# A change to a kernel

A Trainium2 kernel in raw Bass. Each change is traced through the code before it is run; then its result is given, and at the end why.

## The inputs

The reference program's inputs, by name, type and shape:

~~~text
x: float32 [16, 128, 256]
ctx_1024: float32 [16, 128, 256]
mask_Bx1xS2_ik1: int32 [16, 1, 128]
L0_ffn_in_proj_w: float32 [4, 768, 256]
L0_ffn_in_proj_b: float32 [4, 768]
L0_ffn_out_proj_w: float32 [4, 256, 256]
L0_ffn_out_proj_b: float32 [4, 256]
L0_ffn_ln1_w: float32 [4, 256]
L0_ffn_ln1_b: float32 [4, 256]
L0_ffn_lin1_w: float32 [4, 1024, 256]
L0_ffn_lin1_b: float32 [4, 1024]
L0_ffn_lin2_w: float32 [4, 256, 1024]
L0_ffn_lin2_b: float32 [4, 256]
L0_ffn_ln2_w: float32 [4, 256]
L0_ffn_ln2_b: float32 [4, 256]
L0_ffn_gate_w: float32 [4, 256]
L0_ffn_gate_b: float32 [4]
L1_xattn_Wq: float32 [256, 256]
L1_xattn_bq: float32 [256]
L1_xattn_Wk: float32 [256, 256]
L1_xattn_bk: float32 [256]
L1_xattn_Wv: float32 [256, 256]
L1_xattn_bv: float32 [256]
L1_xattn_Wo: float32 [256, 256]
L1_xattn_bo: float32 [256]
L1_ffn_index_b: int32 [512]
L1_ffn_index_t: int32 [512]
L1_ffn_sw1: float32 [128, 256]
L1_ffn_sb1: float32 [128]
L1_ffn_sw2: float32 [128, 256]
L1_ffn_sb2: float32 [128]
L1_ffn_sw3: float32 [256, 128]
L1_ffn_sb3: float32 [256]
L1_ffn_s_ln_g: float32 [128]
L1_ffn_s_ln_b: float32 [128]
L1_ffn_sg_w: float32 [1, 256]
L1_ffn_sg_b: float32 [1]
L1_ffn_eg_w: float32 [8, 256]
L1_ffn_eg_b: float32 [8]
L1_ffn_exp_bias: float32 [8]
L1_ffn_ew1: float32 [8, 128, 256]
L1_ffn_eb1: float32 [8, 128]
L1_ffn_ew2: float32 [8, 128, 256]
L1_ffn_eb2: float32 [8, 128]
L1_ffn_ew3: float32 [8, 256, 128]
L1_ffn_eb3: float32 [8, 256]
L1_ffn_sel_ln_g: float32 [128]
L1_ffn_sel_ln_b: float32 [128]
~~~

## The kernel

This version passes the check below. Parts that the changes do not touch are left out, as marked.

~~~python
import concourse.bass as bass
from concourse import mybir
from contextlib import ExitStack
B, S, D = 16, 128, 256
KC = D // 128
H, HD = 16, 16
E, TOPK = 4, 2
DFF = 1024
FC = DFF // 128
EM, HM, M = 8, 128, 512
MT = M // 128
UNITS = B * TOPK
# ... lines 13 to 19 left out
W_ALL = E * W_EXP
WCH = W_ALL // B
# ... lines 22 to 37 left out
K_ALL = K_ROW + E * 128
def encoder_kernel(nc, x_d, ctx_d, mask_d, w_d, wc_d, vec_d, vc_d, b1_d, gw_d, gb_d, tw_d, tvec_d, tg_d, tb_d,
                   ib_d, it_d, ibr_d, itr_d, cst_d, kst_d, pos_d, out, comb_d):
# ... lines 41 to 46 left out
    with stack:
        def sb(name, shape, dt=f32):
            return stack.enter_context(nc.sbuf_tensor(name, shape, dt))
        ps = stack.enter_context(nc.psum_tensor("ps", [128, 8, 512], f32))
# ... lines 51 to 56 left out
        identb = sb("identb", [128, 128], bf16)
        kst = sb("kst", [128, K_ALL], bf16)
# ... lines 59 to 100 left out
        stage = sb("stage", [128, 2, WCH])
        kraw = vec[:, 0:K_ALL]
# ... lines 103 to 106 left out
        stage_b = stage[:, :, :].rearrange("p a w -> p (a w)").bitcast(bf16)
        wc_hi, wc_lo = stage_b[:, 0:W_CAUS], stage_b[:, W_CAUS:2 * W_CAUS]
        vc = stage[:, :, :].rearrange("p a w -> p (a w)")[:, W_CAUS:W_CAUS + 4 * D]
# ... lines 110 to 120 left out
        (x_in0, x_in1, ctx_in00, ctx_in01, ctx_in10, ctx_in11, cst_in, kst_in, mask_in, w_in0, w_in1, vec_in, b1_in, gw_in, wc_in, vc_in,
         tvec_in) = (sem(n) for n in (
             "x_in0", "x_in1", "ctx_in00", "ctx_in01", "ctx_in10", "ctx_in11", "cst_in", "kst_in", "mask_in", "w_in0", "w_in1", "vec_in", "b1_in",
             "gw_in", "wc_in", "vc_in", "tvec_in"))
        ctx_in = ((ctx_in00, ctx_in01), (ctx_in10, ctx_in11))
        cst_ready, ones_ready, vones_ready, b1_zero, b1_hi, b1_ready, w_hi_ready, w_lo_ready, wc_hi_ready, wc_ready = (
            sem(n) for n in ("cst_ready", "ones_ready", "vones_ready", "b1_zero", "b1_hi", "b1_ready", "w_hi_ready",
# ... lines 128 to 142 left out
        (res1, l1_stats, l1_var, l1_veps, l1_rstd, l1_xn, l1_g, x1_ready, x1b_ready) = (
            sem(n) for n in ("res1", "l1_stats", "l1_var", "l1_veps", "l1_rstd", "l1_xn", "l1_g", "x1_ready",
                             "x1b_ready"))
# ... lines 146 to 152 left out
        s_stats, s_var, s_veps, s_rstd, s_y, s_yT, s_yhi, s_ysplit, s_h, s_hb, s_e, s_e1, s_r, s_a = (
# ... lines 154 to 164 left out
        C1, D1 = UNITS + 1, B + 1
# ... lines 166 to 172 left out
        dg = stage[:, 0, 0:9 * MT * (EM + 1)].rearrange("p (k t e) -> p k t e", k=9, t=MT)
# ... lines 174 to 187 left out
        att = ps[:, 0:4, :].rearrange("p g (s k) -> p g s k", k=128)
        selb = kst[:, K_SEL:K_SEL + 512].rearrange("p (s k) -> p s k", k=128)
        causb = kst[:, K_CS:K_CS + 256].rearrange("p (s k) -> p s k", k=128)
        halves = cst[:, C_HALF:C_HALF + 1]
        def head(g, c, s):
            return 8 * c + 2 * g + s
        b1f = [v[0:E, :, :].rearrange("p h k -> p (h k)"), qk[0:E, :]]
        ya, ta, tb2, tg2 = (y, y2), (t1, o), (t2, ybo[:, 0, :]), (x1, x1b)
        ctx_a = ((ctxb[:, 0, :], ctxb[:, 1, :]), (ctxc[:, :], ybo[:, 1, :]))
        PAIRS = B // 2
        yca_hi, yca_lo = (ycT_hi, hh), (ycT_lo, hl)
        block = stack.enter_context(nc.Block())
        @block.sync
        def _(sp):
            sp.dma_start(x[:, 0:2 * D], x_d[:, 0:2 * D]).then_inc(x_in0, 16)
            sp.dma_start(cst[:, :], cst_d).then_inc(cst_in, 16)
            sp.dma_start(ctx_a[0][0], ctx_d[:, 0:D]).then_inc(ctx_in[0][0], 16)
            sp.dma_start(ctx_a[0][1], ctx_d[:, D:2 * D]).then_inc(ctx_in[0][1], 16)
            sp.dma_start(kraw, kst_d).then_inc(kst_in, 16)
            sp.dma_start(mask_i, mask_d.broadcast_to([128, B * S])).then_inc(mask_in, 16)
            sp.dma_start(stage[:, 0, :], w_d[:, 0:WCH]).then_inc(w_in0, 16)
            sp.dma_start(stage[:, 1, :], w_d[:, WCH:2 * WCH]).then_inc(w_in1, 16)
            sp.dma_start(x[:, 2 * D:], x_d[:, 2 * D:]).then_inc(x_in1, 16)
            sp.dma_start(ctx_a[1][0], ctx_d[:, 2 * D:3 * D]).then_inc(ctx_in[1][0], 16)
            sp.dma_start(ctx_a[1][1], ctx_d[:, 3 * D:4 * D]).then_inc(ctx_in[1][1], 16)
            sp.dma_start(idx_i[:, 0, :], ib_d).then_inc(idx_in, 16)
            sp.dma_start(idx_i[:, 1, :], it_d).then_inc(idx_in, 16)
            sp.dma_start(gw[:, :, :], gw_d).then_inc(gw_in, 16)
            sp.dma_start(gate_b[:, :], gb_d.broadcast_to([128, E])).then_inc(gw_in, 16)
            for half in range(2):
                sp.dma_start(b1f[half], b1_d[:, 512 * half:512 * half + 512]).then_inc(b1_in, 16)
            sp.wait_ge(cst_ready, 1)
            for e in range(E):
                sp.dma_start(vec[:, e * V_EXP:(e + 1) * V_EXP],
                             vec_d[:, e * V_EXP:(e + 1) * V_EXP].broadcast_to([128, V_EXP])).then_inc(vec_in, 16)
            def next_of_pair(i, parity, with_ctx):
                for j in range(2):
                    sp.wait_ge(w_lo_ready, i * 2 + (j + 1))
                    sp.dma_start(stage[:, j, :], w_d[:, ds(i * (2 * WCH) + (2 + j) * WCH, WCH)]).then_inc(
                        w_in1 if j else w_in0, 16)
# ... lines 228 to 231 left out
            with sp.Fori(0, PAIRS // 2 - 1) as p:
                next_of_pair(p * 2, 0, True)
                next_of_pair(p * 2 + 1, 1, True)
            next_of_pair(PAIRS - 2, 0, False)
# ... lines 236 to 259 left out
            def put_tokens(b):
                sp.wait_ge(s_y, b + C1)
                sp.dma_start(comb_d[ds(b * S, S), 0:D], x[:, ds(b * D, D)]).then_inc(s_comb, 16)
                sp.dma_start(comb_d[ds(b * S, S), D:2 * D], t1[:, :]).then_inc(s_comb, 16)
            def put_shared(b):
                sp.wait_ge(s_sum, b + C1)
# ... lines 266 to 273 left out
            with sp.Fori(1, B // 2 - 2) as j:
# ... lines 275 to 293 left out
            sp.wait_ge(d_out, 16 * MT)
        @block.tensor
        def _(pe):
            mm = nc.tensor.matmul
            def transposed(src, bank, c0, n):
                for j in range(n):
                    last = nc.tensor.transpose(ps[:, bank, c0 + 128 * j:c0 + 128 * (j + 1)], src(j), ident)
                return last
            def split_products(dst, lhs_hi, lhs_lo, rhs_hi, rhs_lo, chunks, first=True, final=True):
                for j in range(chunks):
                    mm(dst, lhs_hi(j), rhs_hi(j), start=(first and j == 0), stop=False)
                    mm(dst, lhs_lo(j), rhs_hi(j), start=False, stop=False)
                    last = mm(dst, lhs_hi(j), rhs_lo(j), start=False, stop=(final and j == chunks - 1))
                return last
            pe.wait_ge(cst_ready, 1)
            pe.wait_ge(ones_ready, 1)
            def gate_means(i):
                for j in range(2):
                    pe.wait_ge(a_g, i * 2 + (j + 1))
                    for c in range(KC):
                        last = mm(ps[:, 4 * j + 3, c:c + 1], tg2[j][:, 128 * c:128 * c + 128], ones[:, 0:1],
                                  start=True, stop=True)
                    last.then_inc(a_gm, 1)
            def pair(i, parity, gate, turn):
                n = [i * 2 + (j + 1) for j in range(2)]
                ctx = ctx_a[parity]
                for j in range(2):
                    pe.wait_ge(a_q, n[j])
                    pe.wait_ge(ctx_in[parity][j], turn * 16)
                    transposed(lambda c: ya[j][:, 128 * c:128 * c + 128], 4 * j, 0, KC)
                    transposed(lambda c: ctx[j][:, 128 * c:128 * c + 128], 4 * j, 256, KC).then_inc(a_T, 1)
                for j in range(2):
                    pe.wait_ge(a_split, n[j])
                    split_products(ps[:, 4 * j + 1, 0:128], lambda c: yca_hi[j][:, c, :], lambda c: yca_lo[j][:, c, :],
                                   lambda c: yca_hi[j][:, KC + c, :], lambda c: yca_lo[j][:, KC + c, :],
                                   KC).then_inc(a_s, 1)
                if gate is not None:
                    gate_means(gate)
                for j in range(2):
                    pe.wait_ge(a_p, n[j])
                    transposed(lambda c: ta[j][:, 0:128], 4 * j + 2, 0, 1).then_inc(a_pT, 1)
                for j in range(2):
                    pe.wait_ge(a_pTs, n[j])
                    if gate is not None:
                        pe.wait_ge(a_gmean, gate * 2 + (j + 1))
                    mm(ps[:, 4 * j + 3, 0:D], h[:, 512 + 128 * j:640 + 128 * j], ctx[j],
                       start=True, stop=True).then_inc(a_pv, 1)
            pair(0, 0, None, 1)
            with pe.Fori(0, PAIRS // 2 - 1) as p:
                pair(p * 2 + 1, 1, p * 2, p + 1)
                pair(p * 2 + 2, 0, p * 2 + 1, p + 2)
            pair(PAIRS - 1, 1, PAIRS - 2, PAIRS // 2)
            gate_means(PAIRS - 1)
            pe.wait_ge(g_prod, 1)
            for c in range(KC):
# ... lines 349 to 354 stand in the diff
                if with_ctx:
                    pe.wait_ge(c_ctx, (k - (B - 1)) * 16)
                    last = transposed(lambda c: ctxc[:, 128 * c:128 * c + 128], bank, 256, KC)
                last.then_inc(yT_psum, 1)
            def w_of(base, wh, wl, off, stride, width):
                return (lambda c: wh[:, ds(base + off + c * stride, width)],
                        lambda c: wl[:, ds(base + off + c * stride, width)])
            def yT(src):
                return (lambda c: ycT_hi[:, src + c, :]), (lambda c: ycT_lo[:, src + c, :])
            PROJ_QKV, PROJ_CAUSAL = 12, 18
            def projection(n, k, base, i):
                if i == 0:
                    pe.wait_ge(yT_ready, k + 1)
                j, part = i // 3, i % 3
                if base is None:
                    kind, c = j // KC, j % KC
                    src = c if kind == 0 else KC + c
                    dst = ps[:, 5, 0:D] if kind == 2 else ps[:, 4, D * kind:D * kind + D]
                    off, width, wh, wl = W_QKV + kind * D + c * 3 * D, D, wc_hi, wc_lo
                else:
                    kind, c = (0 if j < KC else 2), j % KC
                    src = c
                    dst = ps[:, 5, 0:D] if kind == 2 else ps[:, 4, :]
                    off, width, wh, wl = base + (W_QKV + kind * D + c * 3 * D), (D if kind == 2 else 2 * D), w_hi, w_lo
                if kind == 2 and c == 0 and part == 0 and (not isinstance(n, int) or n > 1):
                    pe.wait_ge(res1, n - 1)
                lhs = (ycT_hi, ycT_lo, ycT_hi)[part][:, src, :]
                rhs = (wh, wh, wl)[part][:, ds(off, width)]
                ins = mm(dst, lhs, rhs, start=(c == 0 and part == 0), stop=(c == KC - 1 and part == 2))
                if c == KC - 1 and part == 2 and kind != 0:
                    ins.then_inc(v_psum if kind == 2 else qk_psum, 1)
                elif c == KC - 1 and part == 2 and base is not None:
                    ins.then_inc(qk_psum, 1)
# ... lines 388 to 390 left out
            def scores(n, causal):
                pe.wait_ge(qkT_hi, n + 1)
                if causal:
                    for g in range(4):
                        mm(ps[:, g, :], identb[:, :], causb[:, 0:1, :].broadcast_to([128, 4, 128]),
                           start=True, stop=False)
                for c in range(KC):
                    for g in range(4):
                        r = slice(32 * g, 32 * g + 32)
                        last = mm(att[:, g, 2 * c:2 * c + 2, :], qh[r, c, :], khm[r, c, :, :],
                                  start=not causal, stop=(not causal or c == KC - 1))
                last.then_inc(s_psum, 1)
            def shift_transpose(n):
                pe.wait_ge(m_split, n + 1)
                nc.tensor.transpose(ps[:, 4, 0:64].bitcast(bf16),
                                    mtile[:, :, :, :].rearrange("p r a h -> p (r a h)"), identb[:, :]).then_inc(mT_psum, 1)
            def scores_T(n, causal, beside=lambda slot: None):
                pe.wait_ge(qk_split, n + 1)
                pe.wait_ge(mT_sb, n + 1)
                if causal:
                    for g in range(4):
                        mm(ps[:, g, :], identb[:, :], causb[:, 1:2, :].broadcast_to([128, 4, 128]),
                           start=True, stop=False)
                for c in range(KC):
                    for s in range(2):
                        terms = ((khm, qh), (khm, ql), (klm, qh), (None, None))
                        for k, (kt, qt) in enumerate(terms):
                            for g in range(4):
# ... lines 419 to 422 left out
                                last = mm(att[:, g, 2 * c + s, :], lhs, rhs, start=(not causal and k == 0), stop=stop)
# ... lines 424 to 426 left out
            def values(n, bank):
                pe.wait_ge(v_sb, n + 1)
                for g in range(4):
# ... lines 430 to 433 left out
                    for c in range(KC):
                        for s in range(2):
                            hd = head(g, c, s)
                            a, j = hd // 4, hd % 4
                            last = mm(ps[32 * j:32 * j + 32, bank, 128 * a:128 * a + 128], v[:, hd, :],
                                      pT[:, 4 * g + 2 * c + s, :], start=True, stop=True)
                last.then_inc(oT_psum, 1)
            def o_rows(n, bank):
                pe.wait_ge(oT_sb, n + 1)
                transposed(lambda a: oT[:, a, :], bank, 0, 4).then_inc(o_row, 1)
# ... lines 444 to 453 left out
            def x1_transposes(n):
                pe.wait_ge(x1_ready, n + 1)
                transposed(lambda c: x1[:, 128 * c:128 * c + 128], 6, 0, KC).then_inc(x1T_psum, 1)
            def hidden(n, half, base, e):
                if half == 0:
                    pe.wait_ge(x1T_hi, n + 1)
                    if not isinstance(n, int) or n > 0:
# ... lines 461 to 464 left out
                mm(dst, kst[0:64, ds(e * 128 + K_ROW, 128)], b1hl[:, 512 * half:512 * half + 512],
                   start=True, stop=False)
                for c in range(KC):
                    mm(dst, xh[:, c, :], w(w_hi, c), start=False, stop=False)
                    mm(dst, xh[:, c, :], w(w_lo, c), start=False, stop=False)
                if half == 0:
                    pe.wait_ge(x1T_split, n + 1)
                for c in range(KC):
                    last = mm(dst, xl[:, c, :], w(w_hi, c), start=False, stop=(c == KC - 1))
# ... lines 474 to 478 left out
            def second(n, j0, j1, base):
# ... lines 480 to 483 left out
                last = split_products(ps[:, 7, 0:D], lambda j: hh[:, j0 + j, :], lambda j: hl[:, j0 + j, :],
                                      lambda j: w_hi[:, ds(base + (W_L2 + (j0 + j) * D), D)],
                                      lambda j: w_lo[:, ds(base + (W_L2 + (j0 + j) * D), D)],
                                      j1 - j0, first=(j0 == 0), final=(j1 == FC))
                if j1 == FC:
                    last.then_inc(ff_psum, 1)
            def expert(u):
                return pe.value_load(chosen[0:1, ds(u, 1)], min_val=0, max_val=E - 1)
            def weights_of(u):
                e = expert(u)
                return e * W_EXP, e
# ... lines 495 to 515 stand in the diff
                bn = w(n) and w(n)[0]
                values(n, 0)
                qk_transposes(m)
                if f is not None:
                    hidden(f, 1, *wf)
                o_rows(n, 1)
                if f is not None:
                    hidden_T(f, 0)
                    hidden_T(f, 1)
                if next_k is not None:
                    pe.wait_ge(qk_split, m + 1)
                    prep(next_k, next_ctx)
                o_transposes(n, m)
                scores(m, bm is None)
                if f is not None:
                    second(f, 0, 4, wf[0])
                out_proj(n, bn)
                if f is not None:
# ... lines 534 to 540 stand in the diff
            pe.wait_ge(b1_ready, 2)
            pe.wait_ge(vones_ready, 2)
            def places(us):
                known = {}
                def w(u):
                    for i, x in enumerate(us):
                        if x is u:
                            if i not in known:
                                known[i] = weights_of(u)
                            return known[i]
                    return None
# ... lines 552 to 555 left out
            for i in range(PROJ_QKV):
                projection(0, 0, w(0)[0], i)
# ... lines 558 to 562 left out
            with pe.Fori(1, B - 1) as b:
# ... lines 564 to 573 left out
            def sh_transposes(f):
                pe.wait_ge(s_y, f + C1)
                transposed(lambda c: t1[:, 128 * c:128 * c + 128], 7, 0, KC).then_inc(s_yT, 1)
            def sh_hidden(f):
                pe.wait_ge(s_ysplit, f + C1)
                split_products(ps[:, 7, 256:256 + 2 * HM], lambda c: xh[:, c, :], lambda c: xl[:, c, :],
                               *w_of(0, w_hi, w_lo, T_S12, 2 * HM, 2 * HM), KC).then_inc(s_h, 1)
            def sh_z(g):
                pe.wait_ge(s_z, g + C1)
                transposed(lambda c: h[:, 512:512 + HM], 6, 256, 1).then_inc(s_zT, 1)
            def sh_out(g):
                pe.wait_ge(s_zsplit, g + C1)
                split_products(ps[:, 6, 0:D], lambda c: hh[:, 0, :], lambda c: hl[:, 0, :],
                               *w_of(0, w_hi, w_lo, T_S3, D, D), 1).then_inc(s_o, 1)
            def block_c(b, parts, first_weights=False):
                n = b + UNITS
# ... lines 590 to 595 stand in the diff
                    sh_transposes(b - 1)
                if "next" in parts:
                    for i in range(12, PROJ_CAUSAL):
                        projection(n + 1, b + (B + 1), None, i)
                if "att" in parts:
                    if "sh2" in parts and not (isinstance(b, int) and b == 2):
                        pe.wait_ge(s_sh, b + (C1 - 3))
                    values(n, 6)
                if "next" in parts:
                    qk_transposes(n + 1)
                if "sh1" in parts:
                    if first_weights:
                        pe.wait_ge(tw_lo, 2)
                        pe.wait_ge(tw_hi, 2)
                    sh_hidden(b - 1)
                if "att" in parts:
                    o_rows(n, 6)
                if "next" in parts:
                    scores(n + 1, True)
# ... lines 615 to 620 stand in the diff
                    sh_z(b - 2)
                if "att" in parts:
                    out_proj(n, None)
                if "sh2" in parts:
                    sh_out(b - 2)
# ... lines 626 to 632 stand in the diff
            block_c(B - 2, ("att", "next", "sh1", "sh2"))
            block_c(B - 1, ("att", "sh1", "sh2"))
            block_c(B, ("sh1", "sh2"))
            block_c(B + 1, ("sh2",))
            pe.wait_ge(tw_lo, B)
            pe.wait_ge(tw_hi, B)
            pe.wait_ge(d_gather, 16 * MT)
            for t in range(MT):
                last = transposed(lambda c: comb[:, t * 3 * D + D + 128 * c:t * 3 * D + D + 128 * c + 128], 4 + t // 2,
                                  256 * (t % 2), KC)
# ... lines 643 to 656 left out
            def choice(t):
                if t > 0:
                    pe.wait_ge(d_ohb, D1 + t - 1)
                for e in range(EM):
                    last = mm(ps[:, 6 + e // 4, 128 * (e % 4):128 * (e % 4) + 128],
                              identb[0:EM, e:e + 1].broadcast_to([EM, 128]), ohTb[:, 128 * t:128 * t + 128],
                              start=True, stop=True)
                last.then_inc(d_bc, 1)
            def chosen_products(dst, bias, t, masked, chunks, w0, stride):
                mm(dst, ohT[:, 128 * t:128 * t + 128], bias, start=True, stop=False)
                for e in range(EM):
                    for c in range(chunks):
                        w = slice(w0 + c * stride + D * e, w0 + c * stride + D * e + D)
                        mm(dst, masked[:, e, c, :], w_hi[:, w], start=False, stop=False)
                        mm(dst, masked[:, e, chunks + c, :], w_hi[:, w], start=False, stop=False)
                        last = mm(dst, masked[:, e, c, :], w_lo[:, w], start=False, stop=(e == EM - 1 and c == chunks - 1))
# ... lines 673 to 685 left out
                                0).then_inc(d_o, 1)
            assert MT == 4
            for step, t in ((choice, 0), (choice, 1), (chosen_hidden, 0), (choice, 2), (chosen_hidden, 1), (choice, 3),
                            (chosen_z, 0), (chosen_hidden, 2), (chosen_out, 0), (chosen_z, 1), (chosen_hidden, 3),
                            (chosen_out, 1), (chosen_z, 2), (chosen_out, 2), (chosen_z, 3), (chosen_out, 3)):
                step(t)
        @block.scalar
        def _(act):
            A = nc.scalar.activation
            def copy(dst, src):
                return nc.scalar.copy(dst, src)
            act.wait_ge(cst_in, 16)
            copy(identb[:, :], ident)
            act.wait_ge(kst_in, 16)
            copy(kst[:, :], kraw).then_inc(cst_ready, 1)
            with act.Fori(0, B // 2) as i:
                n = [i * 2 + (j + 1) for j in range(2)]
                for j in range(2):
                    act.wait_ge(a_T, n[j])
                    copy(yca_hi[j][:, 0:4, :], ps[:, 4 * j, :].rearrange("p (c k) -> p c k", k=128)).then_inc(a_hi, 1)
                act.wait_ge(w_in0, i * 16 + 16)
                copy(w_hi[:, ds(i * (2 * WCH), WCH)], stage[:, 0, :]).then_inc(w_hi_ready, 1)
                for j in range(2):
                    act.wait_ge(a_bias, n[j])
                    A(ta[j][:, 0:128], ta[j][:, 128:256], ACT.Exp, bias=mx[:, 8 * j + 1:8 * j + 2], scale=SCALE_A,
                      accum_out=mx[:, 8 * j + 2:8 * j + 3]).then_inc(a_p, 1)
                for j in range(2):
                    act.wait_ge(a_pT, n[j])
                    copy(h[:, 512 + 128 * j:640 + 128 * j], ps[:, 4 * j + 2, 0:128]).then_inc(a_pTs, 1)
                act.wait_ge(w_in1, i * 16 + 16)
                copy(w_hi[:, ds(i * (2 * WCH) + WCH, WCH)], stage[:, 1, :]).then_inc(w_hi_ready, 1)
            act.wait_ge(b1_zero, 1)
            act.wait_ge(b1_in, 32)
            copy(b1hl[0:E, 0:512], b1f[0])
            copy(b1hl[0:E, 512:1024], b1f[1]).then_inc(b1_hi, 1)
            act.wait_ge(wc_in, 16)
            act.wait_ge(w_lo_ready, B)
            copy(wc_hi, wc_raw).then_inc(wc_hi_ready, 1)
            act.wait_ge(g_dve, 2)
            A(gl[:, 2, :], gl[:, 1, :], ACT.Exp).then_inc(g_exp, 1)
            def prep(k, n, bank=4):
                act.wait_ge(yT_psum, k + 1)
                copy(ycT_hi[:, 0:n, :], ps[:, bank, 0:128 * n].rearrange("p (c k) -> p c k", k=128)).then_inc(yT_hi, 1)
            def qk_hi(n):
                act.wait_ge(qkT_psum, n + 1)
                copy(qh[:, :, :], ps[:, 4, 0:D].rearrange("p (c k) -> p c k", k=128))
                kk = ps[:, 4, D:2 * D].rearrange("p (c k) -> p c k", k=128)
                for s in range(2):
                    last = A(khm[:, :, s, :], kk, ACT.Copy, scale=mask_eo[s])
                last.then_inc(qkT_hi, 1)
            def shift(n):
                act.wait_ge(mT_psum, n + 1)
                copy(mT[:, :], ps[:, 4, 0:64].bitcast(bf16)).then_inc(mT_sb, 1)
            def exps(n, between):
                act.wait_ge(st_psum, n + 1)
                for a, done in ((0, pT_a), (1, pT_b)):
                    if a:
                        between()
                    A(pT[:, 8 * a:8 * a + 8, :].rearrange("p h q -> p (h q)"),
                      ps[:, 2 * a:2 * a + 2, :].rearrange("p g k -> p (g k)"), ACT.Exp, scale=SCALE_H).then_inc(done, 1)
            def o_evict(n, bank=0):
                act.wait_ge(oT_psum, n + 1)
                copy(oT[:, :, :], ps[:, bank, :].rearrange("p (a q) -> p a q", q=128)).then_inc(oT_sb, 1)
            def oo(n):
                act.wait_ge(oo_psum, n + 1)
                copy(ooh[:, :, :], ps[:, 5, D:2 * D].rearrange("p (c k) -> p c k", k=128)).then_inc(oo_hi, 1)
            def x1_hi(n):
                act.wait_ge(x1T_psum, n + 1)
                copy(xh[:, :, :], ps[:, 6, 0:D].rearrange("p (c k) -> p c k", k=128)).then_inc(x1T_hi, 1)
            def relu(n, half):
                act.wait_ge(h_b if half else h_a, n + 1)
                A(h[:, 512 * half:512 * half + 512], ps[:, 7 - half, :], ACT.Relu).then_inc(h_sb_b if half else h_sb_a, 1)
            def h_hi(n, half):
                act.wait_ge(hT_b if half else hT_a, n + 1)
                copy(hh[:, 4 * half:4 * half + 4, :], ps[:, 7 - half, :].rearrange("p (c k) -> p c k", k=128)).then_inc(
                    hh_b if half else hh_a, 1)
            def block(n, m, f, next_k, tiles=KC):
                exps(n, lambda: x1_hi(f) if f is not None else None)
                if f is not None:
                    relu(f, 0)
                o_evict(n)
                if m is not None:
                    qk_hi(m)
                if f is not None:
                    relu(f, 1)
                    h_hi(f, 0)
                if next_k is not None:
                    prep(next_k, tiles)
                oo(n)
                if f is not None:
                    h_hi(f, 1)
                if m is not None:
# ... lines 778 to 783 left out
            with act.Fori(1, B - 1) as b:
# ... lines 785 to 789 left out
            def tw(c, turn, j):
                act.wait_ge(tw_in1 if j else tw_in0, turn * 16)
                copy(w_hi[:, ds(c * TCH, TCH)], tstage[:, j, :]).then_inc(tw_hi, 1)
            def sh_y(f):
                act.wait_ge(s_yT, f + C1)
                copy(xh[:, :, :], ps[:, 7, 0:D].rearrange("p (c k) -> p c k", k=128)).then_inc(s_yhi, 1)
            def sh_e(f):
                act.wait_ge(s_hb, f + C1)
                A(de[:, 0:HM], h[:, 0:HM], ACT.Exp, scale=-1.0).then_inc(s_e, 1)
            def sh_zhi(g):
                act.wait_ge(s_zT, g + C1)
                copy(hh[:, 0, :], ps[:, 6, 256:256 + HM]).then_inc(s_zhi, 1)
            def block_c(b, parts, weights):
                n = b + UNITS
                first = (lambda: sh_y(b - 1)) if "sh1" in parts else (lambda: None)
                if "att" in parts:
                    exps(n, first)
                else:
                    first()
                for w in weights:
                    tw(*w)
                if "att" in parts:
                    o_evict(n, 6)
                if "next" in parts:
                    qk_hi(n + 1)
                if "sh1" in parts:
                    sh_e(b - 1)
                if "prep" in parts:
                    prep(b + (B + 2), 2 * KC, 4)
                if "att" in parts:
                    oo(n)
                if "sh2" in parts:
                    sh_zhi(b - 2)
                if "next" in parts:
                    shift(n + 1)
            block_c(1, ("att", "next", "prep", "sh1"), [(0, 1, 0), (1, 1, 1)])
            with act.Fori(1, B // 2 - 1) as i:
                for j in range(2):
                    block_c(i * 2 + j, ("att", "next", "prep", "sh1", "sh2"), [(i * 2 + j, i + 1, j)])
            block_c(B - 2, ("att", "next", "sh1", "sh2"), [(B - 2, B // 2, 0)])
            block_c(B - 1, ("att", "sh1", "sh2"), [(B - 1, B // 2, 1)])
            block_c(B, ("sh1", "sh2"), [])
            block_c(B + 1, ("sh2",), [])
            act.wait_ge(tg_in, 16)
            copy(tg_h[:, :, :], tg[:, :, :]).then_inc(tg_hi, 1)
            for i in range(2):
                act.wait_ge(d_xT, D1 + i)
                copy(xT[:, 2 * i:2 * i + 2, 0:KC, :],
# ... lines 838 to 841 left out
            copy(ohTb, ps[0:EM, 4, :]).then_inc(d_oTs, 1)
            copy(ohT, ps[0:EM, 4, :]).then_inc(d_oTs, 1)
            act.wait_ge(d_diff, D1)
            A(dsm[:, 4, :], dsm[:, 3, :], ACT.Exp, scale=-1.0).then_inc(d_we, 1)
            def choice(t):
                act.wait_ge(d_bc, D1 + t)
                copy(ohb[:, t, :, :], ps[:, 6:8, :].rearrange("p a (e k) -> p (a e) k", k=128)).then_inc(d_ohb, 1)
            def hidden_exp(t):
                act.wait_ge(d_h, D1 + t)
                copy(qk[:, 256 * (t % 2):256 * (t % 2) + 256], ps[:, t % 2, 0:2 * HM])
                A(de[:, HM * (t % 2):HM * (t % 2) + HM], ps[:, t % 2, 0:HM], ACT.Exp, scale=-1.0).then_inc(d_e, 1)
            def z_hi(t):
                act.wait_ge(d_zT, D1 + t)
                copy(zT[:, t % 2, 0, :], ps[:, 4 + t % 2, 0:HM]).then_inc(d_zhi, 1)
# ... lines 856 to 859 left out
        def _(dve):
# ... lines 861 to 896 left out
            def pair(i, gate, following):
                n = [i * 2 + (j + 1) for j in range(2)]
                xb = tokens_of(i)
                for j in range(2):
                    dve.wait_ge(a_hi, n[j])
                    tt(yca_lo[j][:, 0:4, :], ps[:, 4 * j, :].rearrange("p (c k) -> p c k", k=128),
                       yca_hi[j][:, 0:4, :], ALU.subtract).then_inc(a_split, 1)
                if gate is not None:
                    gate_tokens(gate)
                for j in range(2):
                    dve.wait_ge(a_s, n[j])
                    dve.wait_ge(a_neg, n[j])
                    tt(tb2[j][:, 0:S], ps[:, 4 * j + 1, 0:S], h[:, 256 * j:256 * j + S], ALU.mult).then_inc(a_sm, 1)
                for j in range(2):
                    dve.wait_ge(a_sm, n[j])
                    tt(ta[j][:, 128:256], tb2[j][:, 0:S], h[:, 256 * j + S:256 * j + 2 * S], ALU.add).then_inc(a_sn, 1)
                for j in range(2):
                    dve.wait_ge(a_sn, n[j])
                    nc.vector.tensor_reduce(mx[:, 8 * j:8 * j + 1], ta[j][:, 128:256], AX.X, ALU.max).then_inc(a_max, 1)
                for j in range(2):
                    dve.wait_ge(a_max, n[j])
                    ts(mx[:, 8 * j + 1:8 * j + 2], mx[:, 8 * j:8 * j + 1], -SCALE_A, None, ALU.mult).then_inc(a_bias, 1)
                if following is not None:
                    pair_stats(following)
                if gate is not None:
                    gate_means(gate)
                for j in range(2):
                    dve.wait_ge(a_p, n[j])
                    nc.vector.reciprocal(mx[:, 8 * j + 3:8 * j + 4], mx[:, 8 * j + 2:8 * j + 3]).then_inc(a_rsum, 1)
                for j in range(2):
                    dve.wait_ge(a_rsum, n[j])
                    ts(mx[:, 8 * j + 4:8 * j + 5], mx[:, 8 * j + 3:8 * j + 4], KEEP, None, ALU.mult).then_inc(a_keep, 1)
                if following is not None:
                    pair_tokens(following)
                for j in range(2):
                    dve.wait_ge(a_keep, n[j])
                    dve.wait_ge(a_pv, n[j])
                    stt(xb[j], ps[:, 4 * j + 3, 0:D], mx[:, 8 * j + 4:8 * j + 5], xb[j], ALU.mult, ALU.add).then_inc(a_x, 1)
                for j in range(2):
                    dve.wait_ge(a_x, n[j])
                    stats(xb[j], 2 + j, i * 2 + j, a_gstats, a_gvar)
# ... lines 938 to 941 left out
            pair(0, None, 1)
            with dve.Fori(1, PAIRS - 1) as i:
                pair(i, i - 1, i + 1)
            pair(PAIRS - 1, PAIRS - 2, None)
            gate_tokens(PAIRS - 1)
            gate_means(PAIRS - 1)
            count = [0]
            def g_link(ins):
                count[0] += 1
                ins.then_inc(g_dve, 1)
                dve.wait_ge(g_dve, count[0])
# ... lines 953 to 1013 left out
            def y_low(k, n, bank=4):
                dve.wait_ge(yT_hi, k + 1)
                tt(ycT_lo[:, 0:n, :], ps[:, bank, 0:128 * n].rearrange("p (c k) -> p c k", k=128), ycT_hi[:, 0:n, :],
# ... lines 1017 to 1020 left out
            def bias_v(n, t, base):
                dve.wait_ge(v_psum, n + 1)
                if not isinstance(n, int) or n > 0:
# ... lines 1024 to 1033 left out
            def maxima(n):
                dve.wait_ge(s_psum, n + 1)
                nc.vector.tensor_reduce(mx[:, :], att.rearrange("p g s k -> p (g s) k"), AX.X, ALU.max,
# ... lines 1037 to 1042 left out
            def o_norm(n, bank=1):
                dve.wait_ge(o_row, n + 1)
                rows = ps[:, bank, :].rearrange("p (h k) -> p h k", k=32)
# ... lines 1046 to 1053 left out
            def sum1(n, slot):
                dve.wait_ge(proj_psum, n + 1)
                dve.wait_ge(ybo_ready, n + 1)
                tt(t1[:, :], ps[:, 5, 0:D], ybo[:, slot, :], ALU.add).then_inc(res1, 1)
                dve.wait_ge(res1, n + 1)
                stats(t1[:, :], 1, n, l1_stats, l1_var)
            def norm1(n):
                dve.wait_ge(l1_rstd, n + 1)
                if not isinstance(n, int) or n > 0:
# ... lines 1063 to 1088 left out
            def block(n, slot, m, f, add, next_k, next_x, causal_m=False):
# ... lines 1090 to 1097 left out
                if next_k is not None:
                    y_of(next_x, next_k, UNITS if isinstance(next_k, int) and next_k >= B else next_k * 2)
# ... lines 1100 to 1108 left out
                if next_k is not None:
                    y_low(next_k, KC if not isinstance(next_k, int) or next_k < B else 2 * KC)
                if m is not None:
                    maxima(m)
                if slot is None:
                    x3(n, n - UNITS)
                else:
                    sum1(n, slot)
# ... lines 1117 to 1126 left out
            def sh_y(b):
                dve.wait_ge(s_rstd, b + C1)
                if not isinstance(b, int) or b > 0:
                    dve.wait_ge(s_comb, b * 32)
                normalized(t1[:, :], at(b), 1).then_inc(s_y, 1)
            def sh_low(f):
                dve.wait_ge(s_yhi, f + C1)
                tt(xl[:, :, :], ps[:, 7, 0:D].rearrange("p (c k) -> p c k", k=128), xh[:, :, :],
                   ALU.subtract).then_inc(s_ysplit, 1)
            def sh_bias(f):
                dve.wait_ge(s_h, f + C1)
                tt(h[:, 0:2 * HM], ps[:, 7, 256:256 + 2 * HM], tvec[:, U_S12:U_S12 + 2 * HM], ALU.add).then_inc(s_hb, 1)
            def sh_gated(f):
                dve.wait_ge(s_e, f + C1)
                ts(de[:, HM:2 * HM], de[:, 0:HM], 1.0, None, ALU.add).then_inc(s_e1, 1)
                dve.wait_ge(s_e1, f + C1)
                nc.vector.reciprocal(de[:, 0:HM], de[:, HM:2 * HM]).then_inc(s_r, 1)
                dve.wait_ge(s_r, f + C1)
                tt(h[:, 2 * HM:3 * HM], h[:, 0:HM], de[:, 0:HM], ALU.mult).then_inc(s_a, 1)
                dve.wait_ge(s_a, f + C1)
                tt(h[:, 3 * HM:4 * HM], h[:, 2 * HM:3 * HM], h[:, HM:2 * HM], ALU.mult).then_inc(s_g, 1)
                dve.wait_ge(s_g, f + C1)
                stats(h[:, 3 * HM:4 * HM], 2, f + UNITS, s_gst, s_gvar)
            def sh_gnorm(f):
                dve.wait_ge(s_grs, f + C1)
                normalized(h[:, 2 * HM:3 * HM], h[:, 3 * HM:4 * HM], 2).then_inc(s_gn, 1)
            def sh_zlow(g):
                dve.wait_ge(s_zhi, g + C1)
                tt(hl[:, 0, :], ps[:, 6, 256:256 + HM], hh[:, 0, :], ALU.subtract).then_inc(s_zsplit, 1)
            def sh_sum(g):
                dve.wait_ge(s_o, g + C1)
                if not isinstance(g, int) or g > 0:
# ... lines 1159 to 1161 left out
            def block_c(b, parts):
# ... lines 1163 to 1165 left out
                if "next" in parts:
                    bias_qk(n + 1, vc, 0)
                if "sh1" in parts:
                    sh_low(b - 1)
                if "next" in parts:
                    bias_v(n + 1, vc, 0)
                if "prep" in parts:
                    y_of(at(b + 2), b + (B + 2))
                if "next" in parts:
                    qk_low(n + 1)
                if "att" in parts:
                    o_norm(n, 6)
                if "sh1" in parts:
                    sh_bias(b - 1)
                if "prep" in parts:
                    y_low(b + (B + 2), 2 * KC, 4)
                if "att" in parts:
                    o_low(n)
                if "next" in parts:
                    maxima(n + 1)
                if "sh2" in parts:
                    sh_zlow(b - 2)
                if "att" in parts:
                    x3(n, b)
                if "sh1" in parts:
                    sh_gated(b - 1)
                if "sh2" in parts:
                    sh_sum(b - 2)
                if "att" in parts:
                    sh_y(b)
                if "sh1" in parts:
                    sh_gnorm(b - 1)
            y_stats_of(at(0), 0)
            y_of(at(0), 0)
            y_low(0, KC)
# ... lines 1201 to 1207 left out
            with dve.Fori(1, B - 1) as b:
# ... lines 1209 to 1214 left out
            sh_y(0)
            add_expert(UNITS - 1, at(B - 1))
            dve.wait_ge(tvec_in, 16)
            block_c(1, ("att", "next", "prep", "sh1"))
            with dve.Fori(2, B - 2) as b:
                block_c(b, ("att", "next", "prep", "sh1", "sh2"))
            block_c(B - 2, ("att", "next", "sh1", "sh2"))
# ... lines 1222 to 1248 left out
            block_c(B - 1, ("att", "sh1", "sh2"))
            block_c(B, ("sh1", "sh2"))
            block_c(B + 1, ("sh2",))
# ... lines 1252 to 1338 left out
        def _(pool):
# ... lines 1340 to 1345 left out
            pool.wait_ge(cst_in, 16)
# ... lines 1347 to 1352 left out
            def weights_low(i, j):
                pool.wait_ge(w_hi_ready, i * 2 + (j + 1))
                tt(w_lo[:, ds(i * (2 * WCH) + j * WCH, WCH)], stage[:, j, :], w_hi[:, ds(i * (2 * WCH) + j * WCH, WCH)],
# ... lines 1356 to 1360 left out
            with pool.Fori(1, PAIRS - 1) as i:
# ... lines 1362 to 1365 left out
            gate_roots(PAIRS - 2)
            weights_low(PAIRS - 1, 0)
            weights_low(PAIRS - 1, 1)
            gate_roots(PAIRS - 1)
# ... lines 1370 to 1375 left out
            def y_bias(u, k, slot, base):
                if not isinstance(u, int) or u > 0:
                    pool.wait_ge(res1, (k - 1) * 2 + (slot + 1) if not isinstance(k, int) else 2 * k + slot - 1)
                pool.wait_ge(y_ready, k + 1)
                tt(ybo[:, slot, :], y[:, :], vec[:, ds(base + V_OUT, D)], ALU.add).then_inc(ybo_ready, 1)
# ... lines 1381 to 1412 left out
            with pool.Fori(1, B - 1) as b:
# ... lines 1414 to 1432 left out
            rstd(1, C1, s_var, s_veps, s_rstd)
# ... lines 1434 to 1438 left out
            def sh_affine(f):
                pool.wait_ge(s_gn, f + C1)
                tt(h[:, 512:512 + HM], h[:, 2 * HM:3 * HM], tvec[:, U_SG:U_SG + HM], ALU.mult).then_inc(s_gg, 1)
                pool.wait_ge(s_gg, f + C1)
                tt(h[:, 512:512 + HM], h[:, 512:512 + HM], tvec[:, U_SB:U_SB + HM], ALU.add).then_inc(s_z, 1)
            def sh_sum(g):
                pool.wait_ge(s_sh, g + C1)
                if not isinstance(g, int) or g > 0:
                    pool.wait_ge(s_out, g * 16)
                tt(fin[:, :], acc[:, :], at(g), ALU.add).then_inc(s_sum, 1)
            def block_c(b, parts, weights):
                if "prep" in parts:
                    y_root(b + (B + 2))
                if "att" in parts:
# ... lines 1453 to 1455 left out
                if "sh1" in parts:
                    rstd(2, b + (C1 - 1), s_gvar, s_gveps, s_grs)
                if "att" in parts:
                    rstd(1, b + C1, s_var, s_veps, s_rstd)
                if "sh1" in parts:
                    sh_affine(b - 1)
                if "sh2" in parts:
                    sh_sum(b - 2)
            pool.wait_ge(tvec_in, 16)
            block_c(1, ("att", "next", "prep", "sh1"), [(0, 0), (1, 1)])
            with pool.Fori(1, B // 2 - 1) as i:
                for j in range(2):
                    block_c(i * 2 + j, ("att", "next", "prep", "sh1", "sh2"), [(i * 2 + j, j)])
            block_c(B - 2, ("att", "next", "sh1", "sh2"), [(B - 2, 0)])
            block_c(B - 1, ("att", "sh1", "sh2"), [(B - 1, 1)])
            block_c(B, ("sh1", "sh2"), [])
            block_c(B + 1, ("sh2",), [])
# ... lines 1473 to 1519 left out
def kernel(**inputs):
# ... lines 1521 to 1542 left out
    cst, kst, pos = _consts(np)
    arrays = {
# ... lines 1545 to 1549 left out
        "ibr": f1["index_b"][None, :], "itr": f1["index_t"][None, :], "cst": cst, "kst": kst, "pos": pos,
# ... lines 1551 to 1559 left out
~~~

## The check

Each version is built for the chip and then run in the instruction-level simulator with its race detector on. The run must end, and the outputs must be finite and agree with the reference within bounds. A version can fail by a data race, a semaphore race, a deadlock, NaN or inf, wrong values, a read of memory that it has not written, or a refusal by the build. The simulator fills memory that was never written with NaN and refuses most reads of bytes that still belong to an earlier tile.

## Change 1, to the kernel above

~~~diff
--- before.py
+++ after.py
@@ -349,6 +349,9 @@
                 last = mm(ps[:, 5, 0:B * E], ones[:, :], gprod[:, c, :, :].rearrange("p b e -> p (b e)"),
                           start=(c == 0), stop=(c == KC - 1))
             last.then_inc(g_log, 1)
+            def dense(bank, count, width=512):
+                for _ in range(count):
+                    mm(ps[:, bank, 0:width], identb[:, :], kst[:, 0:width], start=True, stop=True)
             def prep(k, with_ctx, bank=4):
                 pe.wait_ge(y_ready, k + 1)
                 last = transposed(lambda c: y[:, 128 * c:128 * c + 128], bank, 0, KC)
@@ -495,21 +498,23 @@
             def block(n, m, k, f, w, next_k, next_ctx):
                 wm = []
                 def beside(slot):
-                    if slot == 3:
+                    if slot == 1:
                         wm.append(w(m))
                     if slot == 8 and f is not None:
                         w(f)
                     if slot == 12:
                         w(n)
-                    if 4 <= slot < 16:
-                        projection(m, k, wm[0] and wm[0][0], slot - 4) if slot - 4 < (12 if wm[0] is None else 9) else None
+                    if slot >= 2 and slot - 2 < 12:
+                        projection(m, k, wm[0] and wm[0][0], slot - 2)
+                    elif f is not None:
+                        dense(6, 1, 256)
                 scores_T(n, n is UNITS, beside)
                 bm = wm[0] and wm[0][0]
                 if f is not None:
                     wf = w(f)
                     x1_transposes(f)
                 n_proj = PROJ_CAUSAL if bm is None else PROJ_QKV
-                for i in range(9 if bm is not None else 12, n_proj):
+                for i in range(12, n_proj):
                     projection(m, k, bm, i)
                 if f is not None:
                     hidden(f, 0, *wf)
@@ -534,7 +539,11 @@
                     second(f, 4, FC, wf[0])
                 if next_k is not None:
                     pe.wait_ge(yT_ready, next_k + 1)
+                if f is not None:
+                    dense(6, 4)
                 shift_transpose(m)
+                if f is not None:
+                    dense(6, 3)
             pe.wait_ge(g_ready, 1)
             pe.wait_ge(w_lo_ready, B)
             pe.wait_ge(w_hi_ready, B)
@@ -590,6 +599,7 @@
                 def beside(slot):
                     if "next" in parts and slot < 12:
                         projection(n + 1, b + (B + 1), None, slot)
+                    dense(7, 2, 256)
                 if "att" in parts:
                     scores_T(n, True, beside)
                 if "sh1" in parts:
@@ -615,6 +625,9 @@
                 if "prep" in parts:
                     pe.wait_ge(qk_split, n + 2)
                     prep(b + (B + 2), True, 4)
+                if "next" in parts and "sh1" in parts:
+                    pe.wait_ge(s_hb, b + (C1 - 1))
+                    dense(7, 4)
                 if "att" in parts:
                     o_transposes(n, n + 1 if "next" in parts else None)
                 if "sh2" in parts:
@@ -626,7 +639,11 @@
                 if "next" in parts:
                     if "prep" in parts:
                         pe.wait_ge(yT_ready, b + (B + 3))
+                    if "sh1" in parts:
+                        pe.wait_ge(s_hb, b + (C1 - 1))
+                    dense(7, 8)
                     shift_transpose(n + 1)
+                    dense(7, 3)
             block_c(1, ("att", "next", "prep", "sh1"), True)
             with pe.Fori(2, B - 2) as b:
                 block_c(b, ("att", "next", "prep", "sh1", "sh2"))
~~~

### Trace

1. The diff, hunk by hunk.
   - Hunk 1 defines `dense(bank, count, width=512)`: closed matmuls (`start=True, stop=True`) of `identb` by `kst[:, 0:width]` into `ps[:, bank, 0:width]`. It waits for nothing and increments nothing.
   - Hunk 2, in `block`, moves `w(m)` from slot 3 to slot 1 and projections from slots 4.. to slots 2..13. All 12 now run beside. Other slots write bank 6, columns 0:256, if `f` is set. The tail loop starts at 12.
   - Hunk 3 adds `dense(6, 4)` and `dense(6, 3)` around `shift_transpose(m)`.
   - Hunk 4 adds `dense(7, 2, 256)` in every slot of `block_c`.
   - Hunk 5 adds a wait on `s_hb` and `dense(7, 4)` before `o_transposes`.
   - Hunk 6 adds the same wait, `dense(7, 8)` and `dense(7, 3)` around `shift_transpose(n + 1)`.

2. Operands of `dense`. `K_ALL = K_ROW + E * 128` is at least 512, so `kst[:, 0:512]` is in bounds. `copy(kst[:, :], kraw).then_inc(cst_ready, 1)` follows the `identb` copy, and `scores_T` already reads both. Both are bf16, the output is fp32, and 512 columns fill one bank exactly, within the Trainium skill's PSUM limit for one matmul. This closes.

3. Are the projection indices complete? `scores_T` has 2 x 2 x 4 = 16 slots. They start at 0, since `block_c` uses `slot < 12` for projections 0..11.
   - In `block`, slots 2..13 give i = 0..11. With a base, `PROJ_QKV` = 12 and the tail is empty.
   - Without one, the tail is 12..17.
   - `w(m)` is appended at slot 1, and slot 2 reads it.
   - Each index runs once, in the same order.

4. Do earlier projections overwrite bank 4 or 5 too soon?
   - Bank 4: i = 0 waits `yT_ready` for k + 1, and `scores_T` has already waited `mT_sb`, which covers the shift copy out of bank 4.
   - Bank 5: i = 6 moves from slot 10 to slot 8 and keeps `pe.wait_ge(res1, n - 1)`. For m = 5, n = 4, this wants `res1` = 4, given by `sum1(3)` in the previous DVE block. Its matmul `out_proj(3)` was already issued. There is no cycle.

5. Bank 6 in `block`. Its readers are `x1_hi`, the low part of x1, `relu(f, 1)`, `h_hi(f, 1)` and its low part.
   - `second(f, 4, FC)` multiplies `hh` and `hl` of chunks 4..7, and `hl` comes from bank 6. The waits inside `second` are left out, but the matmuls must follow that low part.
   - `dense(6, 4)`, `dense(6, 3)` and the next block's slots 0, 1, 14, 15 come after it, and before `x1_transposes`, which starts the bank's next use.
   - In the first block with `f`, the attention phase's bank 6 reads are behind `a_pTs`, already waited on.
   - TensorE matmuls write in issue order, per the Trainium skill's PSUM page. No fault in bank 6.

6. Bank 7 in the steady part of `block_c`. Readers are `sh_y` (ACT) and `sh_low` (DVE) of columns 0:256, and `sh_bias` (DVE) of 256:512.
   - At b = 2, `s_hb >= b + (C1 - 1)` is `sh_bias(1)`. Reaching it requires `s_h` of 1, behind `s_ysplit` of 1, so all three reads are done before `dense(7, 4)` and `dense(7, 8)`.
   - Slots of b = 3 follow on PE and are covered. At b = B - 1 the wait was made in block B - 2. Block B has no `att`.

7. Could the new `s_hb` wait deadlock? DVE reaches `sh_bias(b - 1)` after `qk_low(n + 1)` and `o_norm(n, 6)`. Those need `qk_transposes(n + 1)` and `o_rows(n, 6)`, both issued by PE before the wait. `s_h` is issued too. It needs nothing later on PE, so no cycle appears.

8. Entry into `block_c`, b = 1. Which bank 7 reader precedes slot 0? The last `block` has n = UNITS, m = UNITS + 1, f = UNITS - 1. Its `second(f, 4, FC)` finishes `ps[:, 7, 0:D]` with `last.then_inc(ff_psum, 1)`. DVE, or ACT, must then read these 256 columns to form the expert's result. GpSimd cannot read PSUM. The reader's own lines are left out.

9. What does PE wait on between that `ff_psum` and the first `dense(7, 2, 256)`?
   - The end of the block waits `yT_ready` for `next_k`, then `m_split` in `shift_transpose(m)`.
   - `scores_T(UNITS + 1)` waits `qk_split` and `mT_sb`.
   - Slot 0's projection waits `yT_ready` for k + 1 = B + 3, the same value already waited.
   
   None of these names the reader of bank 7.

10. Could one of them cover the reader by DVE order?
    - `y_low` precedes `maxima(m)` in the DVE `block`. For `m_split`, the printed DVE `block_c` calls nothing between `maxima(n + 1)` and its end that could form the split: `sh_zlow`, `x3`, `sh_gated`, `sh_sum`, `sh_y`, `sh_gnorm`. So `m_split` comes from within or before `maxima`.
    - After `maxima` come `x3(n, n - UNITS)` and then the left-out tail of `block`. The bank 7 result is ready only after PE's `out_proj(n)` and the second half of `second`, so its read fits in that tail.
    - A read placed before `maxima` would have to lie in the left-out lines before `y_low`, stalling DVE on nearly the last PE work of the block.

11. Other evidence on that placement. `hidden(n, 0)`, the next bank 7 writer in the ordinary `block`, has an extra guarded wait after `x1T_hi`, under `n > 0`; its semaphore is left out. Such a guard fits a reader that `mT_sb` does not cover. In `block_c(1)` the first former writer of bank 7 was `sh_transposes(0)`, behind `pe.wait_ge(s_y, f + C1)`. `sh_y(0)` is issued on DVE after the whole last `block`, so this wait covers a read in the tail. The new matmuls stand in `scores_T`, ahead of that wait.

12. By hand: PE ends the expert with `ff_psum`, does `dense(6, 4)`, `shift_transpose`, `dense(6, 3)`, gets `mT_sb` from ACT and writes `ps[:, 7, 0:256]` at slot 0. DVE, after `m_split`, may still be in `x3(UNITS)`, with the read of `ps[:, 7, 0:D]` ahead of it. The addresses are identical and no semaphore joins them. The Trainium skill also calls TensorE writing a bank and quadrant while another engine reads it a collision error.

13. Weighing. Bank 6 fillers, projection shifts, `s_hb` waits and operands close. The remaining fault is the first `dense(7, 2, 256)` in `block_c(1)` against the read of the last expert's result. It follows from missing ordering, so it would be met on the first pass through `block_c`. The exact line of the reader is unseen, which leaves some doubt. The forecast is a data race on PSUM bank 7.

Verdict before the run: it fails with a data race (chance of passing: 17 in 100).

### Result

The version failed with a data race.

~~~text
PsumBankConflict: PSUM bank conflict (core 0): DVE READ(ps) and the earlier PE WRITE(ps) both use PSUM bank 7, partitions 0-31, and nothing orders them: the earlier instruction is PE instruction #6086 and engine DVE is only synchronized with PE instructions through #6060.
Prior Instruction I-3056 :  PE Matmult out=[dt.float32@ps_set+3584:[[4096, 128], [1, 256]]] in=[dt.bfloat16@kst_set:[[1280, 128], [1, 256]], dt.bfloat16@identb_set:[[128, 128], [1, 128]]] start_tensor_calc=True stop_tensor_calc=True tile_size=(128, 128) tile_position=(0, 0) 
Current Instruction I-5703 : DVE TensorTensor wait:S[x1b_ready]>=32 out=[dt.float32@t2_set:[[256, 128], [1, 256]]] in=[dt.float32@ps_set+3584:[[4096, 128], [1, 256]], dt.float32@x1b_set:[[256, 128], [1, 256]]] op=AluOpType.add  update:S[res2]++1
~~~

## Trying a fix

Step 12 found this fault: PE #6086 is a `dense(7, 2, 256)` matmul in `block_c(1)`, and the DVE TensorTensor updating `res2` is the unseen reader. PE needs step 11's `s_y` wait for `C1` before `scores_T`; later blocks are covered through `s_hb`.

~~~diff
--- before.py
+++ after.py
@@ -602,4 +602,6 @@
                     dense(7, 2, 256)
                 if "att" in parts:
+                    if first_weights:
+                        pe.wait_ge(s_y, C1)
                     scores_T(n, True, beside)
                 if "sh1" in parts:
~~~

The unchanged `sh_transposes(0)` wrote bank 7 behind this same `s_y` count, so the count should cover the read. The new risk is a deadlock from waiting before `scores_T(UNITS + 1)`. `sh_y(0)` precedes the DVE `block_c(1)` and its printed inputs belong to unit `UNITS`, so no cycle appears, though some lines are left out. Bank 7 conflicts later in `block_c` could have been hidden, but their `s_hb` waits look sufficient. Chance of passing: 88 in 100.

The patched version passed the check.

The run confirms that `s_y` ≥ `C1` covers the reader and brings no deadlock; the patched version was not run on a chip. It cures the race with more order than needed: all of `scores_T(UNITS + 1)` and its projections now also wait for `sh_y(0)`, so that overlap is given up. The add into `t2` is the only read that the message names, so a wait for its `res2` count before the first filler would likely do. All fillers stay.

## Why change 1 failed

The rule, from the Trainium skill's PSUM page, is that two engines need ordering on one bank and quadrant, whether or not they touch the same columns. Before the change, the first bank 7 write of `block_c(1)` was `sh_transposes(0)`. Its `s_y` wait protected the expert's result, because DVE issues `sh_y(0)` after the last expert block's add.

A chip could be harmed: an early filler replaces the expert's sums, and an overlap raises `PSUM_COLLISION`. This was not run.

The trace in hindsight. The forecast was right. Steps 8 to 12 decided it and hold. The reader's line was left out; steps 8, 10 and 11 inferred that it existed, sat late in the DVE block and was not covered. The message settles that the reader exists and is unordered with the filler, and the patched version bears out step 11 on what `s_y` covers. Step 5 rested on unprinted waits inside `second`, so by reading alone its closing of bank 6 was an inference; the patched version passed with those fillers in place. Step 11 also read a left-out guard in `hidden`, and the message does not show that guard.

To carry over. When filler matmuls are put into a PSUM bank ahead of its former first writer, check that the wait protecting the previous reader comes before the filler, above all where one phase hands the bank to the next.
